# A change to a kernel

A Trainium2 kernel in Tile. Each change is traced through the code before it is run; then its result is given, and at the end why.

## The kernel

This version passes the check below. Parts that the changes do not touch are left out, as marked.

~~~python
import math
from contextlib import ExitStack
import concourse.bass as bass
import concourse.tile as tile
from concourse import mybir
from concourse.masks import make_identity
from concourse._compat import with_exitstack
F32 = mybir.dt.float32
AF = mybir.ActivationFunctionType
ALU = mybir.AluOpType
AX = mybir.AxisListType
PSUM = bass.MemoryType.PSUM
P = 128
EPS = 1e-5
@with_exitstack
def tile_perceiver_layer(
# ... lines 17 to 33 left out
    ln_gamma: bass.AP,
    ln_beta: bass.AP,
    router_wT: bass.AP,
    router_b: bass.AP,
    w1: bass.AP,
    b1: bass.AP,
    w2: bass.AP,
    b2: bass.AP,
    out: bass.AP,
):
    nc = tc.nc
    B, T, D = x.shape
    S = context.shape[1]
    NT = B * T
    NTT = NT // P
    ND = D // P
    H = 8
    HD = D // H
    E = b2.shape[0]
    NP1 = w1.shape[1]
    NP2 = w2.shape[1]
    SB = 512
    NSB = -(-S // SB)
    SCALE = 1.0 / math.sqrt(D / 16)
# ... lines 58 to 71 stand in the diff
        return t
    def load_rows(src, name, pool=const):
        t = pool.tile([P, src.shape[0]], F32, name=name)
        nc.scalar.dma_start(out=t, in_=src.partition_broadcast(P))
        return t
    bq_sb = load_cols(bq, "bq_sb")
    bk_sb = load_cols(bk, "bk_sb")
    bv_sb = load_cols(bv, "bv_sb")
    b1_sb = load_cols(b1, "b1_sb")
    attl_sb = load_rows(att_l, "attl_sb")
    attr_sb = load_rows(att_r, "attr_sb")
    rb_sb = load_rows(router_b, "rb_sb")
    b2_sb = const.tile([E, D], F32, name="b2_sb")
    nc.scalar.dma_start(out=b2_sb, in_=b2)
    rw_sb = const.tile([P, ND, E], F32, name="rw_sb")
    nc.scalar.dma_start(out=rw_sb, in_=router_wT)
    same = const.tile([P, P], F32, name="same")
    nc.gpsimd.memset(same, 0.0)
    for i in range(P // T):
        nc.gpsimd.memset(same[i * T : (i + 1) * T, i * T : (i + 1) * T], 1.0)
    stacked = const.tile([P, T], F32, name="stacked")
    nc.vector.tensor_tensor(stacked, ident[:, 0:T], ident[:, T : 2 * T], ALU.add)
    before = const.tile([P, E, E], F32, name="before")
    nc.gpsimd.memset(before, 0.0)
    for e in range(1, E):
        nc.gpsimd.memset(before[:, e, 0:e], 1.0)
    b1_rows = const.tile([P, b1.shape[1] // P, P], F32, name="b1_rows")
    tri = const.tile([P, P], F32, name="tri")
    nc.gpsimd.memset(tri, 1.0)
    nc.gpsimd.affine_select(
        out=tri, in_=tri, pattern=[[1, P]], compare_op=ALU.is_gt, fill=0.0, base=0,
        channel_multiplier=-1,
    )
    ones = const.tile([P, P], F32, name="ones")
    nc.gpsimd.memset(ones, 1.0)
    first = const.tile([P, E], F32, name="first")
    for e in range(E):
        nc.gpsimd.memset(first[:, e : e + 1], float(e * NT))
    masks = const.tile([P, NTT, E], F32, name="masks")
    place = const.tile([P, NTT, 2], mybir.dt.int32, name="place")
    weight = const.tile([P, NTT, 2], F32, name="weight")
    counts = const.tile([1, E], mybir.dt.int32, name="counts")
    dram = ctx.enter_context(tc.tile_pool(name="dram", bufs=1, space=bass.MemoryType.DRAM))
    sorted_x = dram.tile([E * NT, D], F32, name="sorted_x")
# ... lines 116 to 122 stand in the diff
        t = (early if n % (EARLY + LATE) < EARLY else late).tile([P, PAN], F32, tag="panel", name="panel")
        src = w1[e, i, :, 0, :] if i < NP1 else w2[e, i - NP1].rearrange("p c d -> p (c d)")
# ... lines 125 to 130 stand in the diff
        nc.vector.bn_stats(out=stats, in_=src)
# ... lines 132 to 478 stand in the diff
        cols = ffn.enter_context(tc.tile_pool(name="cols", bufs=2))
        gpool = ffn.enter_context(tc.tile_pool(name="gpool", bufs=2))
        tps = ffn.enter_context(tc.tile_pool(name="tps", bufs=2, space=PSUM))
        hps = ffn.enter_context(tc.tile_pool(name="hps", bufs=3, space=PSUM))
        ops = ffn.enter_context(tc.tile_pool(name="ops", bufs=2, space=PSUM))
        PC = PAN // (2 * ND * P)
        PW = PC * P
        NC1 = NP1 * PC
        NC2 = NC1 // NP2
        NB = NT // P
        engines = [mybir.EngineType.PE, mybir.EngineType.Activation, mybir.EngineType.DVE, mybir.EngineType.Pool]
        def load_rows_of(e, j):
            r = rows.tile([P, D], F32, tag="r", name="r")
            at = e * NT + j * P
            nc.gpsimd.dma_start(out=r, in_=sorted_x[at : at + P, :])
            return r
        def turn(r, tag):
            tr = tps.tile([P, ND, P], F32, tag="t", name="t")
            for k in range(ND):
                nc.tensor.transpose(tr[:, k, :], r[:, k * P : (k + 1) * P], ident)
            xT = cols.tile([P, ND, P], F32, tag=tag, name=tag, bufs=NB - 1 if tag == "xT" else 2)
            nc.vector.tensor_copy(xT, tr)
# ... lines 501 to 504 left out
        def dense(e, j, xT):
            r = load_rows_of(e, j + 1) if j + 1 < NB else None
            g = gpool.tile([P, NC1, P], F32, tag="g", name="g")
            for n in range(NC1):
# ... lines 509 to 512 left out
                for half in range(2):
                    for k in range(ND):
                        nc.tensor.matmul(
# ... lines 516 to 519 left out
                            stop=(k == ND - 1),
                        )
                col = e * 2 * NC1 + n
                nc.scalar.activation(
                    g[:, n, :], h[:, 0, :], AF.Silu, bias=b1_sb[:, col : col + 1]
                )
                nc.vector.scalar_tensor_tensor(
                    g[:, n, :],
                    h[:, 1, :],
                    b1_sb[:, col + NC1 : col + NC1 + 1],
                    g[:, n, :],
                    ALU.add,
                    ALU.mult,
                )
            ahead = turn(r, "xT") if j + 1 < NB else None
            o = ops.tile([P, D], F32, tag="o", name="o")
            for n in range(NC1):
# ... lines 537 to 543 stand in the diff
        def narrow(e, j, xT, s):
            G = P // s
            M = NP1 // G
            W = D // G
            gT = gpool.tile([P, M, PC, P], F32, tag="g", name="gT")
            for m in range(M):
                h = hps.tile([P, 2, PC, P], F32, tag="h", name="hn")
                for k in range(ND):
                    for q in range(G):
                        w = panels[e * NPAN + m * G + q].rearrange("p (k c) -> p k c", k=ND)
                        nc.tensor.matmul(
# ... lines 555 to 558 left out
                            stop=(k == ND - 1),
                        )
                    if k == 0:
                        for half in range(2):
                            for c in range(PC):
                                for q in range(G):
                                    at = e * 2 * NC1 + half * NC1 + (m * G + q) * PC + c
                                    nc.tensor.matmul(
                                        h[q * s : (q + 1) * s, half, c, :],
                                        ident[:, at % P : at % P + 1].to_broadcast([P, s]),
                                        b1_rows[:, at // P, :],
# ... lines 570 to 572 left out
                g = gpool.tile([P, PC, P], F32, tag="gn", name="gn")
                nc.scalar.activation(g, h[:, 0], AF.Silu)
                nc.vector.tensor_tensor(g, h[:, 1], g, ALU.mult)
                tr = tps.tile([P, PC, P], F32, tag="t", name="tn")
                for c in range(PC):
                    nc.tensor.transpose(tr[:, c, :], g[:, c, :], ident)
                nc.vector.tensor_copy(gT[:, m], tr)
            o = ops.tile([P, W], F32, tag="o", name="on")
            for n in range(NC1):
                p, c = divmod(n, PC)
                m, i = divmod(p, G)
                for q in range(G):
                    nc.tensor.matmul(
                        o[q * s : (q + 1) * s, :],
                        gT[:, m, c, i * s : (i + 1) * s],
                        w2_chunk(e, n)[:, q * W : (q + 1) * W],
# ... lines 589 to 595 stand in the diff
                nc.gpsimd.dma_start(
                    out=sorted_y[at : at + s, q * W : (q + 1) * W], in_=y[q * s : (q + 1) * s, :]
                )
        def arm(cond, label):
            return tc.If(cond, label=label, preferred_fallthrough_block=True)
        def foretell(cond, label):
            tc.mark_branch_hint_location(label, hint=cond, engines=[mybir.EngineType.PE])
        def level(e, j, xT):
            n = held[e]
            with arm(n <= j * P + 64, f"narrow_{e}_{j}"):
# ... lines 606 to 618 left out
        held = [
            nc.values_load(counts[0:1, e : e + 1], engines=engines, min_val=0, max_val=NT)
            for e in range(E)
        ]
        asked = EARLY
        firsts = [load_rows_of(e, 0) for e in range(2)]
        xT = turn(firsts[0], "x0")
        for e in range(E):
            while asked < min(E * NPAN, e * NPAN + EARLY + LATE):
                load_panel(asked)
                asked += 1
            if e + 2 < E:
                firsts.append(load_rows_of(e + 2, 0))
            xT_next = turn(firsts[e + 1], "x0") if e + 1 < E else None
            level(e, 0, xT)
            xT = xT_next
        for t in range(NTT):
            for c in range(2):
                y = rows.tile([P, D], F32, tag="r", name="back")
                nc.gpsimd.indirect_dma_start(
                    out=y,
                    out_offset=None,
                    in_=sorted_y,
# ... lines 642 to 650 stand in the diff
    def cols(b):
        return b.reshape(-1, P).T
    w1, w2 = a["L0_ffn_w1"], a["L0_ffn_w2"]
    E, H2, D = w1.shape
    hid = H2 // 2
    w1p = w1.reshape(E, 2, hid // 256, 256, D // P, P).transpose(0, 2, 5, 4, 1, 3)
    w1p = w1p.reshape(E, hid // 256, P, 1, -1)
    w2p = w2.reshape(E, D, hid // 512, 4, P).transpose(0, 2, 4, 3, 1)
    rw = a["L0_ffn_router_w"].T.reshape(D // P, P, E).transpose(1, 0, 2)
    laid = {
        "x": a["x"],
        "context": a["ctx_1024"],
        "wqT": a["L0_xattn_Wq"].T,
        "bq": cols(a["L0_xattn_bq"]),
        "wk": a["L0_xattn_Wk"],
        "bk": cols(a["L0_xattn_bk"]),
        "wvT": a["L0_xattn_Wv"].T,
        "bv": cols(a["L0_xattn_bv"]),
        "woT": a["L0_xattn_Wo"].T,
        "bo": a["L0_xattn_bo"],
        "wlT": a["L0_attn_Wl"].T,
        "wrT": a["L0_attn_Wr"].T,
# ... lines 673 to 685 left out
def kernel(**inputs):
# ... lines 687 to 692 left out
    for name, a in _layout(inputs).items():
        arrays[f"in_{name}_dram"] = a
        args.append(
            nc.dram_tensor(
# ... lines 697 to 699 left out
    shape = inputs["x"].shape
    args.append(nc.dram_tensor("out_0_dram", shape, F32, kind="ExternalOutput").ap())
# ... lines 702 to 705 left out
~~~

## The check

Each version is built for the chip and then run in the instruction-level simulator with its race detector on. The run must end, and the outputs must be finite and agree with the reference within bounds. A version can fail by a data race, a semaphore race, a deadlock, NaN or inf, wrong values, a read of memory that it has not written, or a refusal by the build. The simulator fills memory that was never written with NaN and refuses most reads of bytes that still belong to an earlier tile. Tile gives a tile its slot at its first write; tiles of one tag take their slots in the order in which the code first writes them, while other ready work may be reordered; a deadlock over slots is found when the kernel is built.

## Change 1, to the kernel above

~~~diff
--- before.py
+++ after.py
@@ -58,14 +58,14 @@
     xf = x.flatten_outer_dims()
     outf = out.flatten_outer_dims()
     const = ctx.enter_context(tc.tile_pool(name="const", bufs=1))
-    small = ctx.enter_context(tc.tile_pool(name="small", bufs=4))
-    work = ctx.enter_context(tc.tile_pool(name="work", bufs=2))
+    small = ctx.enter_context(tc.tile_pool(name="small", bufs=2))
     ident = const.tile([P, P], F32, name="ident")
     make_identity(nc, ident)
     eps = const.tile([P, 1], F32, name="eps")
     nc.vector.memset(eps, EPS)
-    xs = const.tile([P, NTT, D], F32, name="xs")
-    nc.sync.dma_start(out=xs, in_=xf.rearrange("(t p) d -> p t d", p=P))
+    xs = [const.tile([P, D], F32, name=f"xs{t}") for t in range(NTT)]
+    for t in range(NTT):
+        nc.sync.dma_start(out=xs[t], in_=xf[t * P : (t + 1) * P, :])
     def load_cols(src, name):
         t = const.tile([P, src.shape[1]], F32, name=name)
         nc.scalar.dma_start(out=t, in_=src)
@@ -116,7 +116,7 @@
     sorted_y = dram.tile([E * NT, D], F32, name="sorted_y")
     NPAN = NP1 + NP2
     PAN = w1.shape[4]
-    EARLY, LATE = 9, 8
+    EARLY, LATE = 11, 6
     panels = {}
     def load_panel(n):
         e, i = divmod(n, NPAN)
@@ -125,6 +125,9 @@
         nc.sync.dma_start(out=t, in_=src)
         panels[n] = t
     def layernorm(dst, src):
+        mean, rstd = moments(src)
+        nc.vector.tensor_scalar(dst, src, mean, rstd, ALU.subtract, ALU.mult)
+    def moments(src):
         stats = small.tile([P, 6], F32, tag="stats", name="stats")
         mv = small.tile([P, 2], F32, tag="mv", name="mv")
         rstd = small.tile([P, 1], F32, tag="rstd", name="rstd")
@@ -132,347 +135,380 @@
         nc.vector.bn_aggr(out=mv, in_=stats)
         nc.scalar.activation(rstd, mv[:, 1:2], AF.Sqrt, bias=eps)
         nc.vector.reciprocal(rstd, rstd)
-        nc.vector.tensor_scalar(dst, src, mv[:, 0:1], rstd, ALU.subtract, ALU.mult)
+        return mv[:, 0:1], rstd
     with ExitStack() as attn:
         wide_const = attn.enter_context(tc.tile_pool(name="wide_const", bufs=1))
-        hT = wide_const.tile([P, ND, NT], F32, name="hT")
-        xr = wide_const.tile([P, NTT, D], F32, name="xr")
+        wpool = attn.enter_context(tc.tile_pool(name="wpool", bufs=5))
+        tok = attn.enter_context(tc.tile_pool(name="tok", bufs=2))
+        wide = attn.enter_context(tc.tile_pool(name="wide", bufs=1))
+        ps = attn.enter_context(tc.tile_pool(name="ps", bufs=3, space=PSUM))
+        cross = ExitStack()
+        cpool = cross.enter_context(tc.tile_pool(name="cpool", bufs=8, side="right"))
+        tpool = cross.enter_context(tc.tile_pool(name="tpool", bufs=2, side="right"))
+        def load_weight(src):
+            t = wpool.tile([P, ND, D], F32, tag="w", name="w")
+            nc.sync.dma_start(out=t, in_=src.rearrange("(k p) e -> p k e", p=P))
+            return t
+        wq_sb = load_weight(wqT)
+        wk_sb = load_weight(wk)
         bo_sb = load_rows(bo, "bo_sb", wide_const)
         gamma_sb = load_rows(ln_gamma, "gamma_sb", wide_const)
         beta_sb = load_rows(ln_beta, "beta_sb", wide_const)
-        wpool = attn.enter_context(tc.tile_pool(name="wpool", bufs=3))
-        ps = attn.enter_context(tc.tile_pool(name="ps", bufs=2, space=PSUM))
-        def load_weight(src, eng):
-            t = wpool.tile([P, ND, D], F32, tag="w", name="w")
-            eng.dma_start(out=t, in_=src.rearrange("(k p) e -> p k e", p=P))
-            return t
-        def transpose_tile(dst, src, t):
+        def turned(src, tag, pool=tok):
             tr = ps.tile([P, ND, P], F32, tag="tr", name="tr")
             for k in range(ND):
                 nc.tensor.transpose(tr[:, k, :], src[:, k * P : (k + 1) * P], ident)
-            nc.vector.tensor_copy(dst[:, :, t * P : (t + 1) * P], tr)
-        def project_T(dst, w, src, bias):
+            dst = pool.tile([P, ND, P], F32, tag=tag, name=tag)
+            nc.vector.tensor_copy(dst, tr)
+            return dst
+        def project_T(w, src):
+            mm = ps.tile([P, ND, P], F32, tag="mm", name="mm")
             for m in range(ND):
-                mm = ps.tile([P, NT], F32, tag="mm", name="mm", bufs=3)
                 for k in range(ND):
                     nc.tensor.matmul(
-                        mm,
+                        mm[:, m, :],
                         w[:, k, m * P : (m + 1) * P],
                         src[:, k, :],
                         start=(k == 0),
                         stop=(k == ND - 1),
                     )
-                if bias is None:
-                    nc.vector.tensor_copy(dst[:, m, :], mm)
-                else:
-                    nc.scalar.activation(
-                        dst[:, m, :], mm, AF.Identity, bias=bias[:, m : m + 1]
-                    )
-        def project(w, src, t):
-            mm = ps.tile([P, D], F32, tag="mm", name="mm", bufs=3)
+            return mm
+        def project(w, src):
+            mm = ps.tile([P, D], F32, tag="mm", name="mm")
             for k in range(ND):
                 nc.tensor.matmul(
-                    mm,
-                    src[:, k, t * P : (t + 1) * P],
-                    w[:, k, :],
-                    start=(k == 0),
-                    stop=(k == ND - 1),
+                    mm, src[:, k, :], w[:, k, :], start=(k == 0), stop=(k == ND - 1)
                 )
             return mm
-        with ExitStack() as cross:
-            cpool = cross.enter_context(tc.tile_pool(name="cpool", bufs=7))
-            tpool = cross.enter_context(tc.tile_pool(name="tpool", bufs=2))
-            one = cross.enter_context(tc.tile_pool(name="one", bufs=1))
-            for i in range(b1.shape[1] // P):
-                tr = ps.tile([P, P], F32, tag="tr", name="tr")
-                nc.tensor.transpose(tr, b1_sb[:, i * P : (i + 1) * P], ident)
-                nc.vector.tensor_copy(b1_rows[:, i, :], tr)
-            wq_sb = load_weight(wqT, nc.sync)
-            wk_sb = load_weight(wk, nc.sync)
-            wv_sb = load_weight(wvT, nc.gpsimd)
-            wo_sb = load_weight(woT, nc.gpsimd)
-            for t in range(NTT):
-                xn = work.tile([P, D], F32, tag="xn", name="xn")
-                layernorm(xn, xs[:, t, :])
-                transpose_tile(hT, xn, t)
-            qT = one.tile([P, ND, NT], F32, tag="qT", name="qT")
-            project_T(qT, wq_sb, hT, bq_sb)
-            qkT = one.tile([P, ND, NT], F32, tag="qkT", name="qkT")
-            project_T(qkT, wk_sb, qT, None)
-            qb = one.tile([P, NTT], F32, tag="qb", name="qb")
-            qb_ps = ps.tile([P, NTT], F32, tag="sc", name="qb_ps")
-            for t in range(NTT):
+        def add_bias(dst, mm, bias):
+            for m in range(ND):
+                nc.scalar.activation(dst[:, m, :], mm[:, m, :], AF.Identity, bias=bias[:, m : m + 1])
+        qks, qbs = [], []
+        def queries(t):
+            xn = tok.tile([P, D], F32, tag="xr", name="xn")
+            layernorm(xn, xs[t])
+            hT = turned(xn, "hT")
+            qT = tok.tile([P, ND, P], F32, tag="vT", name="qT", bufs=1)
+            add_bias(qT, project_T(wq_sb, hT), bq_sb)
+            qk = tok.tile([P, ND, P], F32, tag="qk", name="qk", bufs=NTT)
+            nc.vector.tensor_copy(qk, project_T(wk_sb, qT))
+            qb_ps = ps.tile([P, 1], F32, tag="sc", name="qb_ps", bufs=2)
+            for k in range(ND):
+                nc.tensor.matmul(
+                    qb_ps, qT[:, k, :], bk_sb[:, k : k + 1], start=(k == 0), stop=(k == ND - 1)
+                )
+            qb = small.tile([P, 1], F32, tag="qb", name="qb", bufs=NTT)
+            nc.vector.tensor_scalar(qb, qb_ps, SCALE, None, ALU.mult)
+            qks.append(qk)
+            qbs.append(qb)
+        cs, scs, mxs, waiting, issued = {}, {}, {}, [], []
+        def in_line(ins):
+            if issued:
+                tc.add_manual_dep(
+                    ins.ins,
+                    issued[-1].ins.name,
+                    mybir.DependencyInfo(
+                        mybir.DependencyClass.NoSync, mybir.DependencyReason.DATA
+                    ),
+                    reason="order of the cross-attention",
+                )
+            issued.append(ins)
+        def load_context(t, j):
+            n = min(SB, S - j * SB)
+            for i in range(2):
+                src = context[2 * t + i, j * SB : j * SB + n, :]
+                if n == SB:
+                    c = cpool.tile([P, SB // P, D], F32, tag="c", name="c")
+                    nc.sync.dma_start(out=c, in_=src.rearrange("(c p) d -> p c d", p=P))
+                else:
+                    assert n <= P
+                    c = cpool.tile([P, 1, D], F32, tag="cl", name="cl", bufs=3)
+                    nc.sync.dma_start(out=c[:n, 0, :], in_=src)
+                cs[t, j, i] = c
+        def scores(t, j):
+            n = min(SB, S - j * SB)
+            if j == 0:
+                scs[t] = tpool.tile([P, S], F32, tag="sc", name="sc", bufs=2)
+                mxs[t] = small.tile([P, NSB], F32, tag="mx", name="mx")
+            sc_ps = ps.tile([P, SB], F32, tag="sc", name="sc_ps", bufs=2)
+            def product(k, cT):
+                for i in range(2):
+                    in_line(
+                        nc.tensor.matmul(
+                            sc_ps[i * T : (i + 1) * T, :n],
+                            qks[t][:, k, i * T : (i + 1) * T],
+                            cT[i],
+                            start=(k == 0),
+                            stop=(k == ND - 1),
+                        )
+                    )
+                if k == ND - 1:
+                    blk = scs[t][:, j * SB : j * SB + n]
+                    nc.scalar.activation(blk, sc_ps[:, :n], AF.Identity, bias=qbs[t], scale=SCALE)
+                    nc.vector.tensor_reduce(mxs[t][:, j : j + 1], blk, AX.X, ALU.max)
+            def copy(i, dst, tr):
+                if i:
+                    nc.scalar.copy(dst, tr)
+                else:
+                    nc.vector.tensor_copy(dst, tr)
+            if n == SB:
                 for k in range(ND):
-                    nc.tensor.matmul(
-                        qb_ps[:, t : t + 1],
-                        qT[:, k, t * P : (t + 1) * P],
-                        bk_sb[:, k : k + 1],
-                        start=(k == 0),
-                        stop=(k == ND - 1),
-                    )
-            nc.vector.tensor_scalar(qb, qb_ps, SCALE, None, ALU.mult)
-            for t in range(NTT):
-                cs = {}
-                for j in range(NSB):
+                    cT = tpool.tile([P, 2, SB], F32, tag="cT", name="cT", bufs=4)
+                    for i in range(2):
+                        tr = ps.tile([P, SB], F32, tag="tr", name="tr")
+                        for c in range(SB // P):
+                            in_line(
+                                nc.tensor.transpose(
+                                    tr[:, c * P : (c + 1) * P],
+                                    cs[t, j, i][:, c, k * P : (k + 1) * P],
+                                    ident,
+                                )
+                            )
+                        copy(i, cT[:, i, :], tr)
+                    if waiting:
+                        waiting.pop(0)()
+                    waiting.append(lambda k=k, cT=cT: product(k, [cT[:, 0, :], cT[:, 1, :]]))
+            else:
+                cT = tpool.tile([P, 2, ND, n], F32, tag="cT", name="cT", bufs=4)
+                for i in range(2):
+                    tr = ps.tile([P, ND, n], F32, tag="tr", name="tr")
+                    for k in range(ND):
+                        in_line(
+                            nc.tensor.transpose(
+                                tr[:, k, :], cs[t, j, i][:n, 0, k * P : (k + 1) * P], ident[:n, :n]
+                            )
+                        )
+                    copy(i, cT[:, i], tr)
+                if waiting:
+                    waiting.pop(0)()
+                def products():
+                    for k in range(ND):
+                        product(k, [cT[:, 0, k, :], cT[:, 1, k, :]])
+                waiting.append(products)
+        def all_waiting():
+            while waiting:
+                waiting.pop(0)()
+        def average(t):
+            nmax = small.tile([P, 1], F32, tag="nmax", name="nmax")
+            nc.vector.tensor_reduce(nmax, mxs[t], AX.X, ALU.max, negate=True)
+            ssum = small.tile([P, 1], F32, tag="ssum", name="ssum")
+            nc.scalar.activation(scs[t], scs[t], AF.Exp, bias=nmax, accum_out=ssum)
+            rsum = small.tile([P, 1], F32, tag="rsum", name="rsum")
+            nc.vector.reciprocal(rsum, ssum)
+            av = ps.tile([P, D], F32, tag="mm", name="av")
+            pTs = {}
+            for j in range(NSB + 1):
+                if j < NSB:
                     n = min(SB, S - j * SB)
-                    for i in range(2):
-                        src = context[2 * t + i, j * SB : j * SB + n, :]
-                        if n == SB:
-                            c = cpool.tile([P, SB // P, D], F32, tag="c", name="c")
-                            nc.sync.dma_start(
-                                out=c, in_=src.rearrange("(c p) d -> p c d", p=P)
-                            )
-                        else:
-                            assert n <= P
-                            c = cpool.tile([P, 1, D], F32, tag="cl", name="cl", bufs=3)
-                            nc.sync.dma_start(out=c[:n, 0, :], in_=src)
-                        cs[j, i] = c
-                sc = one.tile([P, S], F32, tag="sc", name="sc")
-                mx = small.tile([P, NSB], F32, tag="mx", name="mx")
-                for j in range(NSB):
-                    n = min(SB, S - j * SB)
-                    cT = []
-                    for i in range(2):
-                        ct = tpool.tile([P, ND, SB], F32, tag="cT", name="cT")
-                        for k in range(ND):
-                            tr = ps.tile([P, SB], F32, tag="tr", name="tr")
-                            for c in range(-(-n // P)):
-                                w = min(P, n - c * P)
-                                nc.tensor.transpose(
-                                    tr[:, c * P : c * P + w],
-                                    cs[j, i][:w, c, k * P : (k + 1) * P],
-                                    ident[:w, :w],
-                                )
-                            if k % 2:
-                                nc.scalar.copy(ct[:, k, :n], tr[:, :n])
-                            else:
-                                nc.vector.tensor_copy(ct[:, k, :n], tr[:, :n])
-                        cT.append(ct)
-                    sc_ps = ps.tile([P, SB], F32, tag="sc", name="sc_ps")
-                    for k in range(ND):
-                        for i in range(2):
-                            r = t * P + i * T
-                            nc.tensor.matmul(
-                                sc_ps[i * T : (i + 1) * T, :n],
-                                qkT[:, k, r : r + T],
-                                cT[i][:, k, :n],
-                                start=(k == 0),
-                                stop=(k == ND - 1),
-                            )
-                    blk = sc[:, j * SB : j * SB + n]
-                    nc.scalar.activation(
-                        blk, sc_ps[:, :n], AF.Identity, bias=qb[:, t : t + 1], scale=SCALE
-                    )
-                    nc.vector.tensor_reduce(mx[:, j : j + 1], blk, AX.X, ALU.max)
-                nmax = small.tile([P, 1], F32, tag="nmax", name="nmax")
-                nc.vector.tensor_reduce(nmax, mx, AX.X, ALU.max, negate=True)
-                ssum = small.tile([P, 1], F32, tag="ssum", name="ssum")
-                nc.scalar.activation(sc, sc, AF.Exp, bias=nmax, accum_out=ssum)
-                rsum = small.tile([P, 1], F32, tag="rsum", name="rsum")
-                nc.vector.reciprocal(rsum, ssum)
-                av = ps.tile([P, D], F32, tag="mm", name="av", bufs=3)
-                for j in range(NSB):
-                    n = min(SB, S - j * SB)
+                    w = min(P, n)
                     nch = -(-n // P)
                     tr = ps.tile([P, SB // P, P], F32, tag="tr", name="tr")
                     for c in range(nch):
-                        w = min(P, n - c * P)
                         s0 = j * SB + c * P
-                        nc.tensor.transpose(tr[:w, c, :], sc[:, s0 : s0 + w], ident)
+                        in_line(nc.tensor.transpose(tr[:w, c, :], scs[t][:, s0 : s0 + w], ident))
                     pT = tpool.tile([P, SB // P, P], F32, tag="pT", name="pT")
-                    w = min(P, n)
                     nc.vector.tensor_copy(pT[:w, :nch, :], tr[:w, :nch, :])
+                    pTs[j] = pT, w, nch
+                if j > 0:
+                    pT, w, nch = pTs[j - 1]
                     for c in range(nch):
                         for i in range(2):
-                            nc.tensor.matmul(
-                                av[i * T : (i + 1) * T, :],
-                                pT[:w, c, i * T : (i + 1) * T],
-                                cs[j, i][:w, c, :],
-                                start=(j == 0 and c == 0),
-                                stop=(j == NSB - 1 and c == nch - 1),
+                            in_line(
+                                nc.tensor.matmul(
+                                    av[i * T : (i + 1) * T, :],
+                                    pT[:w, c, i * T : (i + 1) * T],
+                                    cs[t, j - 1, i][:w, c, :],
+                                    start=(j == 1 and c == 0),
+                                    stop=(j == NSB and c == nch - 1),
+                                )
                             )
-                avg = work.tile([P, D], F32, tag="xn", name="avg")
-                nc.vector.tensor_scalar(avg, av, rsum, None, ALU.mult)
-                transpose_tile(hT, avg, t)
-                if t < 2:
-                    zeros = one.tile([P, D], F32, tag="zeros", name="zeros")
-                    nc.gpsimd.tensor_scalar(zeros, avg, 0.0, 0.0, ALU.is_equal, ALU.mult)
-                    for e in range(E):
-                        nc.gpsimd.dma_start(
-                            out=(sorted_x, sorted_y)[t][e * NT : (e + 1) * NT, :].rearrange(
-                                "(j p) d -> p j d", p=P
-                            ),
-                            in_=zeros.unsqueeze(1).to_broadcast([P, NTT, D]),
-                        )
-            vT = one.tile([P, ND, NT], F32, tag="qT", name="vT")
-            project_T(vT, wv_sb, hT, bv_sb)
-            for t in range(NTT):
-                mm = project(wo_sb, vT, t)
-                nc.gpsimd.tensor_tensor(xs[:, t, :], xs[:, t, :], bo_sb, ALU.add)
-                nc.vector.tensor_tensor(xs[:, t, :], mm, xs[:, t, :], ALU.add)
-        early = ctx.enter_context(tc.tile_pool(name="early", bufs=EARLY, side="right"))
-        with ExitStack() as selfa:
-            one = selfa.enter_context(tc.tile_pool(name="selfone", bufs=1))
-            wide = selfa.enter_context(tc.tile_pool(name="wide", bufs=2))
-            probs = [one.tile([P, H, P], F32, tag=f"probs{i}", name=f"probs{i}") for i in range(2)]
-            for pr in probs:
-                nc.gpsimd.memset(pr, 0.0)
-            wl_sb = load_weight(wlT, nc.gpsimd)
-            wr_sb = load_weight(wrT, nc.gpsimd)
-            wf_sb = load_weight(wfT, nc.gpsimd)
-            for n in range(EARLY):
-                load_panel(n)
-            hs = one.tile([P, NTT, D], F32, tag="hs", name="hs")
-            scattered = []
-            for t in range(NTT):
-                layernorm(hs[:, t, :], xs[:, t, :])
-                transpose_tile(hT, hs[:, t, :], t)
-            def half_score(dst, f, att):
-                lk = wide.tile([P, H, HD], F32, tag="lk", name="lk")
-                nc.vector.scalar_tensor_tensor(lk, f, 0.01, f, ALU.mult, ALU.max)
+            avg = tok.tile([P, D], F32, tag="avg", name="avg", bufs=1)
+            nc.vector.tensor_scalar(avg, av, rsum, None, ALU.mult)
+            return avg
+        def clear(rows_of, avg):
+            zeros = wide.tile([P, D], F32, tag="y", name="zeros")
+            nc.gpsimd.tensor_tensor(zeros, avg, avg, ALU.is_lt)
+            for e in range(E):
+                nc.gpsimd.dma_start(
+                    out=rows_of[e * NT : (e + 1) * NT, :].rearrange("(j p) d -> p j d", p=P),
+                    in_=zeros.unsqueeze(1).to_broadcast([P, NTT, D]),
+                )
+        def mix(t, avg):
+            vT = tok.tile([P, ND, P], F32, tag="vT", name="vT", bufs=1)
+            add_bias(vT, project_T(wv_sb, turned(avg, "hT")), bv_sb)
+            nc.gpsimd.tensor_tensor(xs[t], xs[t], bo_sb, ALU.add)
+            nc.vector.tensor_tensor(xs[t], project(wo_sb, vT), xs[t], ALU.add)
+        probs = [wide_const.tile([P, H, P], F32, name=f"probs{i}") for i in range(1)]
+        for pr in probs:
+            nc.gpsimd.memset(pr, 0.0)
+        def half_score(dst, f, att):
+            lk = wide.tile([P, H, HD], F32, tag="lk", name="lk", bufs=2)
+            nc.vector.scalar_tensor_tensor(lk, f, 0.01, f, ALU.mult, ALU.max)
+            nc.vector.tensor_tensor(lk, lk, att.unsqueeze(1).to_broadcast([P, H, HD]), ALU.mult)
+            nc.vector.tensor_reduce(dst, lk, AX.X, ALU.add)
+        def per_head(a):
+            return a.unsqueeze(2).to_broadcast([a.shape[0], H, T])
+        def attend(t):
+            hs = wide.tile([P, D], F32, tag="hs", name="hs")
+            layernorm(hs, xs[t])
+            hT = turned(hs, "hT")
+            fr = wide.tile([P, H, HD], F32, tag="fr", name="fr")
+            fl = wide.tile([P, H, HD], F32, tag="fl", name="fl")
+            nc.scalar.copy(fr.rearrange("p h d -> p (h d)"), project(wr_sb, hT))
+            nc.scalar.copy(fl.rearrange("p h d -> p (h d)"), project(wl_sb, hT))
+            sl = small.tile([P, H], F32, tag="sl", name="sl")
+            sr = small.tile([P, H], F32, tag="sr", name="sr")
+            half_score(sr, fr, attr_sb)
+            dg = wide.tile([P, H, T], F32, tag="lk", name="dg", bufs=2)
+            nc.vector.tensor_tensor(
+                dg, stacked.unsqueeze(1).to_broadcast([P, H, T]), per_head(sr), ALU.mult
+            )
+            srb = ps.tile([P, H, T], F32, tag="sc", name="srb", bufs=2)
+            nc.tensor.matmul(srb, same, dg, start=True, stop=True)
+            half_score(sl, fl, attl_sb)
+            score = wide.tile([P, H, T], F32, tag="fl", name="score")
+            nc.vector.tensor_tensor(score, srb, per_head(sl), ALU.add)
+            mx = small.tile([P, H], F32, tag="mxh", name="mxh")
+            nc.vector.tensor_reduce(mx, score, AX.X, ALU.max)
+            nc.vector.tensor_tensor(score, score, per_head(mx), ALU.subtract)
+            nc.scalar.activation(score, score, AF.Exp)
+            ssum = small.tile([P, H], F32, tag="sumh", name="sumh")
+            nc.vector.tensor_reduce(ssum, score, AX.X, ALU.add)
+            nc.vector.reciprocal(ssum, ssum)
+            pr = probs[0]
+            for i in range(P // T):
+                r = slice(i * T, (i + 1) * T)
                 nc.vector.tensor_tensor(
-                    lk, lk, att.unsqueeze(1).to_broadcast([P, H, HD]), ALU.mult
-                )
-                nc.vector.tensor_reduce(dst, lk, AX.X, ALU.add)
-            def per_head(a):
-                return a.unsqueeze(2).to_broadcast([a.shape[0], H, T])
-            for t in range(NTT):
-                fl = wide.tile([P, H, HD], F32, tag="fl", name="fl")
-                fr = wide.tile([P, H, HD], F32, tag="fr", name="fr")
-                nc.scalar.copy(fl.rearrange("p h d -> p (h d)"), project(wl_sb, hT, t))
-                nc.scalar.copy(fr.rearrange("p h d -> p (h d)"), project(wr_sb, hT, t))
-                sl = small.tile([P, H], F32, tag="sl", name="sl")
-                sr = small.tile([P, H], F32, tag="sr", name="sr")
-                half_score(sl, fl, attl_sb)
-                half_score(sr, fr, attr_sb)
-                dg = wide.tile([P, H, T], F32, tag="dg", name="dg")
-                nc.vector.tensor_tensor(
-                    dg,
-                    stacked.unsqueeze(1).to_broadcast([P, H, T]),
-                    per_head(sr),
-                    ALU.mult,
-                )
-                srb = ps.tile([P, H, T], F32, tag="sc", name="srb")
-                nc.tensor.matmul(srb, same, dg, start=True, stop=True)
-                score = wide.tile([P, H, T], F32, tag="score", name="score")
-                nc.vector.tensor_tensor(score, srb, per_head(sl), ALU.add)
-                mx = small.tile([P, H], F32, tag="mxh", name="mxh")
-                nc.vector.tensor_reduce(mx, score, AX.X, ALU.max)
-                nc.vector.tensor_tensor(score, score, per_head(mx), ALU.subtract)
-                nc.scalar.activation(score, score, AF.Exp)
-                ssum = small.tile([P, H], F32, tag="sumh", name="sumh")
-                nc.vector.tensor_reduce(ssum, score, AX.X, ALU.add)
-                nc.vector.reciprocal(ssum, ssum)
-                pr = probs[t % 2]
-                for i in range(P // T):
-                    r = slice(i * T, (i + 1) * T)
-                    nc.vector.tensor_tensor(
-                        pr[r, :, i * T : (i + 1) * T],
-                        score[r],
-                        per_head(ssum[r, :]),
-                        ALU.mult,
-                    )
-                prT = wide.tile([P, H, P], F32, tag="prT", name="prT")
-                for g in range(2):
-                    tr = ps.tile([P, H // 2, P], F32, tag="tr", name="tr")
-                    for c in range(H // 2):
-                        nc.tensor.transpose(tr[:, c, :], pr[:, g * (H // 2) + c, :], ident)
-                    nc.scalar.copy(prT[:, g * (H // 2) : (g + 1) * (H // 2), :], tr)
-                sa_ps = ps.tile([P, ND, P], F32, tag="mm", name="sa_ps", bufs=3)
-                for h in range(H):
-                    r = (h % 2) * HD
-                    nc.tensor.matmul(
-                        sa_ps[r : r + HD, h // 2, :],
-                        fr[:, h, :],
-                        prT[:, h, :],
-                        start=True,
-                        stop=True,
-                    )
-                saT = wide.tile([P, ND, P], F32, tag="saT", name="saT")
-                nc.scalar.copy(saT, sa_ps)
-                y = wide.tile([P, D], F32, tag="y", name="y")
-                nc.vector.tensor_tensor(y, project(wf_sb, saT, 0), hs[:, t, :], ALU.add)
-                layernorm(y, y)
-                nc.gpsimd.tensor_tensor(y, y, gamma_sb, ALU.mult)
-                nc.gpsimd.tensor_tensor(y, y, beta_sb, ALU.add)
-                nc.vector.tensor_tensor(xs[:, t, :], xs[:, t, :], y, ALU.add)
-                xn = xr[:, t, :]
-                layernorm(xn, xs[:, t, :])
-                tr = ps.tile([P, ND, P], F32, tag="tr", name="tr")
-                for k in range(ND):
-                    nc.tensor.transpose(tr[:, k, :], xn[:, k * P : (k + 1) * P], ident)
-                rT = wide.tile([P, ND, P], F32, tag="rT", name="rT")
-                nc.vector.tensor_copy(rT, tr)
-                lg_ps = ps.tile([P, E], F32, tag="sc", name="lg_ps")
-                for k in range(ND):
-                    nc.tensor.matmul(
-                        lg_ps, rT[:, k, :], rw_sb[:, k, :], start=(k == 0), stop=(k == ND - 1)
-                    )
-                lg = small.tile([P, E], F32, tag="lg", name="lg")
-                nc.vector.tensor_tensor(lg, lg_ps, rb_sb, ALU.add)
-                full = [P, E, E]
-                above = small.tile(full, F32, tag="above", name="above")
-                equal = small.tile(full, F32, tag="equal", name="equal")
-                other = lg.unsqueeze(1).to_broadcast(full)
-                mine = lg.unsqueeze(2).to_broadcast(full)
-                nc.vector.tensor_tensor(above, other, mine, ALU.is_gt)
-                nc.vector.tensor_tensor(equal, other, mine, ALU.is_equal)
-                nc.vector.tensor_tensor(equal, equal, before, ALU.mult)
-                nc.vector.tensor_tensor(above, above, equal, ALU.add)
-                rank = small.tile([P, E], F32, tag="rank", name="rank")
-                nc.vector.tensor_reduce(rank, above, AX.X, ALU.add)
-                nc.vector.tensor_scalar(masks[:, t, :], rank, 1.5, None, ALU.is_lt)
-                pos = ps.tile([P, E], F32, tag="sc", name="pos")
-                for u in range(t + 1):
-                    nc.tensor.matmul(
-                        pos, tri if u == t else ones, masks[:, u, :], start=(u == 0), stop=(u == t)
-                    )
-                picks = small.tile([P, 2, E], F32, tag="picks", name="picks")
-                nc.vector.tensor_scalar(picks[:, 0, :], rank, 0.5, None, ALU.is_lt)
-                nc.vector.tensor_scalar(picks[:, 1, :], rank, 1.0, None, ALU.is_equal)
-                top = small.tile([P, 1], F32, tag="top", name="top")
-                nc.vector.tensor_reduce(top, lg, AX.X, ALU.max, negate=True)
-                told = small.tile([P, 2, E], F32, tag="told", name="told")
-                nc.scalar.activation(told[:, 1, :], lg, AF.Exp, bias=top)
-                nc.vector.tensor_tensor(told[:, 1, :], told[:, 1, :], masks[:, t, :], ALU.mult)
-                norm = small.tile([P, 1], F32, tag="norm", name="norm")
-                nc.vector.tensor_reduce(norm, told[:, 1, :], AX.X, ALU.add)
-                nc.vector.reciprocal(norm, norm)
-                nc.vector.tensor_scalar(told[:, 1, :], told[:, 1, :], norm, None, ALU.mult)
-                nc.vector.tensor_tensor(told[:, 0, :], pos, first, ALU.add)
-                both = small.tile([P, 2, 2, E], F32, tag="both", name="both")
-                nc.vector.tensor_tensor(
-                    both,
-                    picks.unsqueeze(2).to_broadcast([P, 2, 2, E]),
-                    told.unsqueeze(1).to_broadcast([P, 2, 2, E]),
-                    ALU.mult,
-                )
-                found = small.tile([P, 2, 2], F32, tag="found", name="found")
-                nc.vector.tensor_reduce(found, both, AX.X, ALU.add)
-                nc.vector.tensor_copy(place[:, t, :], found[:, :, 0])
-                nc.vector.tensor_copy(weight[:, t, :], found[:, :, 1])
-                for c in range(2):
-                    scattered.append(
-                        nc.gpsimd.indirect_dma_start(
-                            out=sorted_x,
-                            out_offset=bass.IndirectOffsetOnAxis(ap=place[:, t, c : c + 1], axis=0),
-                            in_=xn,
-                            in_offset=None,
-                        )
-                    )
-                tg = ps.tile([E, P], F32, tag="tr", name="tg")
-                nc.tensor.transpose(tg, told[:, 1, :], ident)
-                gT = small.tile([E, P], F32, tag="gT", name="gT")
-                nc.scalar.copy(gT, tg)
-                mm = ps.tile([P, D], F32, tag="mm", name="mm", bufs=3)
-                nc.tensor.matmul(mm, gT, b2_sb, start=True, stop=True)
-                nc.vector.tensor_tensor(xs[:, t, :], mm, xs[:, t, :], ALU.add)
-            cnt = ps.tile([1, E], F32, tag="sc", name="cnt")
-            for t in range(NTT):
+                    pr[r, :, i * T : (i + 1) * T], score[r], per_head(ssum[r, :]), ALU.mult
+                )
+            prT = wide.tile([P, H, P], F32, tag="prT", name="prT")
+            for g in range(2):
+                tr = ps.tile([P, H // 2, P], F32, tag="tr", name="tr")
+                for c in range(H // 2):
+                    nc.tensor.transpose(tr[:, c, :], pr[:, g * (H // 2) + c, :], ident)
+                nc.scalar.copy(prT[:, g * (H // 2) : (g + 1) * (H // 2), :], tr)
+            sa_ps = ps.tile([P, ND, P], F32, tag="mm", name="sa_ps")
+            for h in range(H):
+                r = (h % 2) * HD
                 nc.tensor.matmul(
-                    cnt, ones[:, 0:1], masks[:, t, :], start=(t == 0), stop=(t == NTT - 1)
-                )
-            nc.vector.tensor_copy(counts, cnt)
+                    sa_ps[r : r + HD, h // 2, :], fr[:, h, :], prT[:, h, :], start=True, stop=True
+                )
+            saT = tok.tile([P, ND, P], F32, tag="vT", name="saT", bufs=1)
+            nc.scalar.copy(saT, sa_ps)
+            nc.gpsimd.tensor_tensor(xs[t], xs[t], beta_sb, ALU.add)
+            y = wide.tile([P, D], F32, tag="y", name="y")
+            nc.vector.tensor_tensor(y, project(wf_sb, saT), hs, ALU.add)
+            mean, rstd = moments(y)
+            nc.vector.scalar_tensor_tensor(y, y, mean, gamma_sb, ALU.subtract, ALU.mult)
+            nc.vector.scalar_tensor_tensor(xs[t], y, rstd, xs[t], ALU.mult, ALU.add)
+        def route(t):
+            xn = tok.tile([P, D], F32, tag="xr", name="xr")
+            layernorm(xn, xs[t])
+            rT = turned(xn, "hT")
+            lg_ps = ps.tile([P, E], F32, tag="sc", name="lg_ps", bufs=2)
+            for k in range(ND):
+                nc.tensor.matmul(
+                    lg_ps, rT[:, k, :], rw_sb[:, k, :], start=(k == 0), stop=(k == ND - 1)
+                )
+            lg = small.tile([P, E], F32, tag="lg", name="lg")
+            nc.vector.tensor_tensor(lg, lg_ps, rb_sb, ALU.add)
+            full = [P, E, E]
+            above = small.tile(full, F32, tag="above", name="above", bufs=2)
+            equal = small.tile(full, F32, tag="equal", name="equal", bufs=2)
+            other = lg.unsqueeze(1).to_broadcast(full)
+            mine = lg.unsqueeze(2).to_broadcast(full)
+            nc.vector.tensor_tensor(above, other, mine, ALU.is_gt)
+            nc.vector.tensor_tensor(equal, other, mine, ALU.is_equal)
+            nc.vector.tensor_tensor(equal, equal, before, ALU.mult)
+            nc.vector.tensor_tensor(above, above, equal, ALU.add)
+            rank = small.tile([P, E], F32, tag="rank", name="rank")
+            nc.vector.tensor_reduce(rank, above, AX.X, ALU.add)
+            nc.vector.tensor_scalar(masks[:, t, :], rank, 1.5, None, ALU.is_lt)
+            pos = ps.tile([P, E], F32, tag="sc", name="pos", bufs=2)
+            for u in range(t + 1):
+                nc.tensor.matmul(
+                    pos, tri if u == t else ones, masks[:, u, :], start=(u == 0), stop=(u == t)
+                )
+            picks = small.tile([P, 2, E], F32, tag="picks", name="picks")
+            nc.vector.tensor_scalar(picks[:, 0, :], rank, 0.5, None, ALU.is_lt)
+            nc.vector.tensor_scalar(picks[:, 1, :], rank, 1.0, None, ALU.is_equal)
+            top = small.tile([P, 1], F32, tag="top", name="top")
+            nc.vector.tensor_reduce(top, lg, AX.X, ALU.max, negate=True)
+            told = small.tile([P, 2, E], F32, tag="told", name="told")
+            nc.scalar.activation(told[:, 1, :], lg, AF.Exp, bias=top)
+            nc.vector.tensor_tensor(told[:, 1, :], told[:, 1, :], masks[:, t, :], ALU.mult)
+            norm = small.tile([P, 1], F32, tag="norm", name="norm")
+            nc.vector.tensor_reduce(norm, told[:, 1, :], AX.X, ALU.add)
+            nc.vector.reciprocal(norm, norm)
+            nc.vector.tensor_scalar(told[:, 1, :], told[:, 1, :], norm, None, ALU.mult)
+            nc.vector.tensor_tensor(told[:, 0, :], pos, first, ALU.add)
+            both = small.tile([P, 2, 2, E], F32, tag="both", name="both", bufs=2)
+            nc.vector.tensor_tensor(
+                both,
+                picks.unsqueeze(2).to_broadcast([P, 2, 2, E]),
+                told.unsqueeze(1).to_broadcast([P, 2, 2, E]),
+                ALU.mult,
+            )
+            found = small.tile([P, 2, 2], F32, tag="found", name="found")
+            nc.vector.tensor_reduce(found, both, AX.X, ALU.add)
+            nc.vector.tensor_copy(place[:, t, :], found[:, :, 0])
+            nc.vector.tensor_copy(weight[:, t, :], found[:, :, 1])
+            for c in range(2):
+                nc.gpsimd.indirect_dma_start(
+                    out=sorted_x,
+                    out_offset=bass.IndirectOffsetOnAxis(ap=place[:, t, c : c + 1], axis=0),
+                    in_=xn,
+                    in_offset=None,
+                )
+            tg = ps.tile([E, P], F32, tag="tr", name="tg")
+            nc.tensor.transpose(tg, told[:, 1, :], ident)
+            gT = small.tile([E, P], F32, tag="gT", name="gT", bufs=2)
+            nc.scalar.copy(gT, tg)
+            mm = ps.tile([P, D], F32, tag="mm", name="mm")
+            nc.tensor.matmul(mm, gT, b2_sb, start=True, stop=True)
+            nc.vector.tensor_tensor(xs[t], mm, xs[t], ALU.add)
+        for t in range(NTT):
+            queries(t)
+        for j in range(NSB):
+            load_context(0, j)
+        wv_sb = load_weight(wvT)
+        wo_sb = load_weight(woT)
+        wr_sb = load_weight(wrT)
+        for j in range(NSB):
+            scores(0, j)
+        wl_sb = load_weight(wlT)
+        wf_sb = load_weight(wfT)
+        for i in range(b1.shape[1] // P):
+            tr = ps.tile([P, P], F32, tag="tr", name="tr")
+            nc.tensor.transpose(tr, b1_sb[:, i * P : (i + 1) * P], ident)
+            nc.vector.tensor_copy(b1_rows[:, i, :], tr)
+        for t in range(NTT):
+            if t + 1 < NTT:
+                for j in range(NSB):
+                    load_context(t + 1, j)
+                scores(t + 1, 0)
+            else:
+                all_waiting()
+            avg = average(t)
+            if t < 2:
+                clear([sorted_x, sorted_y][t], avg)
+            if t + 1 == NTT:
+                cross.close()
+                early = ctx.enter_context(tc.tile_pool(name="early", bufs=EARLY, side="right"))
+                for n in range(EARLY):
+                    load_panel(n)
+            mix(t, avg)
+            attend(t)
+            route(t)
+            if t + 1 < NTT:
+                for j in range(1, NSB):
+                    scores(t + 1, j)
+        cnt = ps.tile([1, E], F32, tag="sc", name="cnt", bufs=2)
+        for t in range(NTT):
+            nc.tensor.matmul(
+                cnt, ones[:, 0:1], masks[:, t, :], start=(t == 0), stop=(t == NTT - 1)
+            )
+        nc.vector.tensor_copy(counts, cnt)
     with ExitStack() as ffn:
         late = ffn.enter_context(tc.tile_pool(name="late", bufs=LATE))
         rows = ffn.enter_context(tc.tile_pool(name="rows", bufs=6))
@@ -537,7 +573,7 @@
                 nc.tensor.matmul(
                     o, g[:, n, :], w2_chunk(e, n), start=(n == 0), stop=(n == NC1 - 1)
                 )
-            y = work.tile([P, D], F32, tag="y", name="y")
+            y = gpool.tile([P, D], F32, tag="y", name="y")
             nc.scalar.copy(y, o)
             nc.gpsimd.dma_start(out=sorted_y[e * NT + j * P : e * NT + (j + 1) * P, :], in_=y)
             return ahead
@@ -589,7 +625,7 @@
                         start=(n == 0),
                         stop=(n == NC1 - 1),
                     )
-            y = work.tile([P, W], F32, tag="y", name="yn")
+            y = gpool.tile([P, W], F32, tag="y", name="yn")
             nc.scalar.copy(y, o)
             at = e * NT + j * P
             for q in range(G):
@@ -642,9 +678,9 @@
                     in_offset=bass.IndirectOffsetOnAxis(ap=place[:, t, c : c + 1], axis=0),
                 )
                 nc.vector.scalar_tensor_tensor(
-                    xs[:, t, :], y, weight[:, t, c : c + 1], xs[:, t, :], ALU.mult, ALU.add
-                )
-            nc.sync.dma_start(out=outf[t * P : (t + 1) * P, :], in_=xs[:, t, :])
+                    xs[t], y, weight[:, t, c : c + 1], xs[t], ALU.mult, ALU.add
+                )
+            nc.sync.dma_start(out=outf[t * P : (t + 1) * P, :], in_=xs[t])
 def _layout(v):
     import numpy as np
     a = {k: np.asarray(x) for k, x in v.items()}
~~~

### Trace

1. The diff, in order.
- `small` goes from 4 to 2 bufs; `work` goes. `xs` becomes a list of [P, D] tiles, one DMA each.
- `EARLY, LATE` goes from 9, 8 to 11, 6.
- `layernorm` is split, with `moments` returning mean and rstd.
- The new pool is `tok`; `wide`, `ps` (3 bufs), `cpool` (8) and `tpool` are opened anew, the last two on the right side. `wpool` has 5 slots and all its loads are on sync.
- Queries run per tile. `scores` delays its products through `waiting`, and `in_line` chains PE instructions.
- `average`, `clear`, `mix`, `attend` and `route` run per t, with one `probs`. `cross.close()` comes before `early`.
- FFN `y` and `yn` move to `gpool`, tag "y". The final sum uses `xs[t]`.

2. Shapes. `r = (h % 2) * HD` with `r + HD` filling 128 rows suggests HD=64, D=512, ND=4. `ident[:, T : 2 * T]` and the two halves i give T=64. `w1p` gives PAN = 4·2·256 = 2048, so a panel is 8 KiB. The old code held 2·full "c" tiles per t in 7 slots, so there are at most 3 full context blocks. B, E and S are not printed.

3. PSUM space. Tag "tr" has 3, "mm" 3 and "sc" 2 (every user passes `bufs=2`). The largest tiles, [P, ND, P], [P, SB] and [P, H, T], are 2048 bytes, one bank each. That is 8 banks of 8, which fits exactly. The FFN PSUM pools open after `attn` ends.

4. Accumulation groups. In `project_T` the four m groups share a bank, but each finishes k=0..3 before the next start clears the bits, and finished data stays. In `sc_ps` and `av` the two open groups lie on partitions 0-63 and 64-127, different quadrants. The Trainium skill's PSUM page makes the zero region bank by quadrant, so neither start disturbs the other half. `sa_ps` uses single-matmul groups only.

5. Do the delayed products use the right variables? `lambda k=k, cT=cT` binds both; `product` closes over the `sc_ps`, `t`, `j`, `n` of its own `scores` call. `products` closes over that call's own `cT`. For scores(0,0): k=0 queues; k=1 pops product 0; k=3 pops product 2; product 3 stays. scores(0,1) pops it at its k=0, before its own first write of `sc_ps`.

6. Is the last product of t issued before `average(t)`? For a middle t, `scores(t + 1, 0)` pops it at its first k. For the last t, `all_waiting()` does. The item then left over belongs to t+1 and writes `scs[t+1]`, which `average(t)` does not read. Ordering is right.

7. Can slot "sc" in PSUM deadlock? `sc_ps` of (t+1,0) is held across average, mix, attend and route of t. `srb`, `lg_ps`, `pos` rotate through the other slot; each is drained by a VectorE read that needs nothing from the held one. After route, `scores(t+1,1)` pops product 3 first and frees the held slot. The cycle does not form.

8. Slots in `cpool`. With 2 full blocks, 4 tiles for t and 4 for t+1 make 8. With 3, six are held, (1,0) takes slots 7 and 8, and later loads wait for `average(0)`. A tail uses "cl": 2 held, one free, the fourth waits for `average(0)`. Does `average(0)` through `attend(0)` need a sync load behind the blocked ones? `wv`, `wo`, `wr`, `wl`, `wf` are all requested before `load_context(1, ...)`. `scores(1,0)` needs only its own pair. Nothing waits in a ring.

9. `wpool`: wq, wk, wv, wo, wr fill 5 slots; wl and wf take the slots of wq and wk, whose last reads are in `queries`, earlier in code. Fine.

10. `tpool`: "sc" 2 bufs: `scs[2]` is first written after `average(0)`. "cT" 4 bufs against one delayed. "pT" 2 bufs: pT(j) is made before pT(j-1) is consumed, so two live. The tail "cT" is [P, 2, ND, n], n ≤ 128, no larger than [P, 2, SB]; its transposes fill all 128 partitions, so no unwritten bytes are read. In `average`, `pT[:w]` is read only over w.

11. The manual chain follows code order: each new instruction is linked to `issued[-1]`. Every link and every slot wait points backwards, save the loads of step 8 awaiting `average`, which do not precede anything `average` needs.

12. `wide` with 1 buf. `score` shares tag "fl"; its first write follows `half_score(sl, fl, ...)`, the last reader of fl. `dg` and two `lk` tiles rotate in 2 slots; the second `lk` reuses the first one's slot, already reduced. `zeros` shares "y": `y` waits for its DMAs. "vT" serves qT, vT and saT, each dead before the next. `fr` lives until `sa_ps`, before the next attend writes it.

13. `small` with 2 bufs: `mx` of t+1 is first written after `average(t)` has read that of t, so two slots are enough. `qb` and `qk` have NTT bufs. The `mv` slice returned by `moments` is used at once.

14. Values. Old: xs + ((y−mean)·rstd·gamma + beta). New: xs + beta, then (y−mean)·gamma, then ·rstd + xs. Equal. `hs` is computed before beta is added, and the sum `project + hs` is kept. `probs[0]` keeps its off-diagonal zeros; only diagonal blocks are rewritten. `avg < avg` gives 0 for finite avg. `clear` of `sorted_x` at t=0 precedes `route(0)`'s scatter in code; both name the same DRAM tile, so Tile orders them. `sorted_y` is cleared at t=1.

15. Legality. `is_lt` on GpSimd has SBUF operands only; the Trainium skill does not list comparisons per engine. Mean and rstd are [P, 1] fp32 scalars. No GpSimd instruction touches PSUM.

16. SBUF space, assuming NTT=4 and S a little over 1024. Right: cpool 64+6, tpool about 8.5+16+4, near 98 KiB. Left: const about 15, wide_const 10, wpool 40, tok 20, wide 16, small 2-3, near 104. The sum is near 202 KiB of about 208. With `early` (88) in place of cross it is near 192. The exact total cannot be formed, since B, E and S are unprinted.

17. Pool lifetimes. `cross` is alone on the right and closes after `average(NTT-1)`, the last reader of `cs` and `scs`; `early` then opens there. Mix, attend and route use only left pools.

18. Panels. Panels 0..10 satisfy n % 17 < 11 and `asked = EARLY`. Loads stop at e·NPAN+16, replacing e·NPAN−1, already finished. `y` in `gpool` replaces the removed `work` slots. No use of `work`, `xr` or the old `hT` remains in the printed lines.

19. Forecast. No fault follows from the printed lines. The riskiest access is the `sc_ps` slot held across attend and route; it is closed by `waiting.pop(0)()` in `scores(t + 1, 1)` and by the second "sc" slot. The remaining doubts are the SBUF total and the comparison on GpSimd. A pass is expected.

Verdict before the run: it passes the check (chance of passing: 80 in 100).

### Result

The version was refused by the build.

~~~text
AssertionError: tensor_tensor on nc.gpsimd: is_lt with in0 dt.float32, in1 dt.float32 and out dt.float32 has no Pool-engine datapath: with a floating-point out the Pool engine runs only pow, or add, subtract and mult on floating-point inputs (neuron-cc: NCC_IBIR766 "the Pool engine only supports pow/add/subtract/mult for float TensorTensor", or NCC_IXCG966 / NCC_IXCG083 when in0 is a 32- or 64-bit integer); use nc.vector.tensor_tensor
  line 739, in kernel: tile_perceiver_layer(tc, *args)
  line 494, in tile_perceiver_layer: clear([sorted_x, sorted_y][t], avg)
  line 330, in clear: nc.gpsimd.tensor_tensor(zeros, avg, avg, ALU.is_lt)
~~~

## Trying a fix

The build refuses one instruction. Its message says that with a floating-point out the Pool engine runs only `pow`, or `add`, `subtract` and `mult` on floating-point inputs; here in0, in1 and out are all dt.float32 and the operation is `is_lt`. Step 15 left exactly this comparison open. The line is in `clear`, reached from `clear([sorted_x, sorted_y][t], avg)`. The change set it off by replacing the old `tensor_scalar` of `zeros` with `nc.gpsimd.tensor_tensor(zeros, avg, avg, ALU.is_lt)`. The other printed `nc.gpsimd.tensor_tensor` calls use `ALU.add`. A repair has to write zeros with an allowed operation. `ALU.subtract` of `avg` from itself does so for finite values, and keeps the engine and the wait on `avg`; `nc.vector`, which the message suggests, would move the work.

~~~diff
--- before.py
+++ after.py
@@ -328,5 +328,5 @@
         def clear(rows_of, avg):
             zeros = wide.tile([P, D], F32, tag="y", name="zeros")
-            nc.gpsimd.tensor_tensor(zeros, avg, avg, ALU.is_lt)
+            nc.gpsimd.tensor_tensor(zeros, avg, avg, ALU.subtract)
             for e in range(E):
                 nc.gpsimd.dma_start(
~~~

`ALU.subtract` on float32 operands is in the list that the message prints, and a finite `avg` minus itself is exactly 0.0, so both sorted buffers are still cleared. Operands, tiles, slots and dependencies stay as they were, so the patch adds no space. The risk lies in what the refusal hid: the SBUF total with unprinted sizes, the slots around `in_line`, and the races. The slot orders recounted in the trace hold, so a pass is likelier than not. Chance of passing: 80 in 100.

The patched version passed the check.

The run confirms that the build accepts `ALU.subtract` there and that the version passes the check; it was not run on a chip. The patch cures the fault, since the refused operation is gone and the engine stays Pool. It gives up no part of the change and adds no order. The zeros now rest on a finite `avg`: an infinity or a NaN minus itself is NaN, whereas no value is less than itself. No other printed line needs the same mend.

## Why change 1 failed

The rule is the one that the message prints: which operations a floating-point Pool `tensor_tensor` may have. No slot, order or value matters.

Before the change, `nc.gpsimd.tensor_scalar(zeros, avg, 0.0, 0.0, ALU.is_equal, ALU.mult)` made the zeros. It is another instruction, which the passing version shows that the build accepts. Change 1 kept the engine but altered the instruction form, and so lost that protection.

On a chip. The build refuses this version, so no program exists and nothing reaches a chip.

The trace in hindsight. Step 15 stopped short. It says, truly, that "`is_lt` on GpSimd has SBUF operands only". The memory placement was checked, but whether Pool runs that operation in this instruction form was left unsettled. Step 14 had worked out the value of `avg < avg` without asking whether Pool can compute it. Step 19 kept the comparison as a doubt, but it named the `sc_ps` slot the riskiest access, said that "No fault follows from the printed lines" and forecast a pass. All three were wrong: the refused instruction stands in a printed line.

The printed diff gave a warning. The old zeros came from `tensor_scalar` with `ALU.is_equal`, so its success said nothing of `tensor_tensor` with `ALU.is_lt`. The other printed Pool `tensor_tensor` calls, old and new, use `ALU.add` or `ALU.mult`, and the other printed `tensor_tensor` comparisons, such as those for `above` and `equal`, are on `nc.vector`.

The other doubt of step 19, the SBUF total, did not come true: the patched version was built and passed.

To carry over. When a change adds a Pool `tensor_tensor`, or rewrites another instruction into one, check its operation and dtypes on that engine as well as where its operands lie. By the message, a Pool `tensor_tensor` with a floating-point out may only be `pow`, or `add`, `subtract` or `mult` on floating-point inputs.
